# A change to a kernel

A Trainium2 kernel in raw Bass. Each change is traced through the code before it is run; then its result is given, and at the end why.

## The inputs

From the reference program:

~~~python
kernel_name = 'mk_macaron_d2_jaxref_r8_5f0de3'
~~~

The reference program's inputs, by name, type and shape:

~~~text
L0_attn_tokens: float32 [4, 512, 128]
L0_attn_norm_w: float32 [128]
L0_attn_Wq: float32 [128, 1024]
L0_attn_Wkv: float32 [128, 2048]
L0_attn_Wout: float32 [1024, 128]
L0_attn_Wg: float32 [128, 16]
L0_ffn_W1: float32 [512, 128]
L0_ffn_b1: float32 [512]
L0_ffn_W2: float32 [128, 512]
L0_ffn_b2: float32 [128]
L1_attn_ln_gamma: float32 [128]
L1_attn_ln_beta: float32 [128]
L1_attn_w_qkv: float32 [3072, 128]
L1_attn_w_out: float32 [128, 1024]
L1_attn_b_out: float32 [128]
L1_ffn_Wg: float32 [128, 8]
L1_ffn_bg: float32 [8]
L1_ffn_W1: float32 [8, 128, 512]
L1_ffn_W2: float32 [8, 512, 128]
L1_ffn_W3: float32 [8, 128, 512]
~~~

## The kernel

This version passes the check below. Parts that the changes do not touch are left out, as marked.

~~~python
import math
from contextlib import ExitStack
import concourse.bass as bass
from concourse import mybir
from concourse.bass import ds
F32 = mybir.dt.float32
F16 = mybir.dt.float16
BF16 = mybir.dt.bfloat16
I32 = mybir.dt.int32
U32 = mybir.dt.uint32
ALU = mybir.AluOpType
ACT = mybir.ActivationFunctionType
AX = mybir.AxisListType
PHASES = ("ffn", "attn0", "ffn", "moe", "attn1", "moe")
def macaron_block(nc: bass.Bass, ins, out, phases):
    tokens = ins["L0_attn_tokens"]
    NB, SEQ, D = tokens.shape
    P = 128
# ... lines 19 to 32 left out
    HB = H // P
    TOPK = 2
    PARTS = 2
    HNT = NT // PARTS
    HCH = NCH // PARTS
    HT = (TOPK * TOK // PARTS + EXPERTS * (P - 1)) // P
    ETILES = PARTS * HT
    W_UP = 64.0
    LN_EPS = 1e-5
    RMS_EPS = 2.0 ** -23
    Q_UP = W_UP * DH ** -0.5
    EXP_LIFT = 4.0
    NEG = -1e30
    assert (P, CH, 2 * DH, TPC, TPB, HB) == (128, 512, 128, 4, 4, 4) and D == P
    ctx = ExitStack()
    with ctx:
        def sb(name, shape, dt):
            return ctx.enter_context(nc.sbuf_tensor(name, shape, dt))
        def sem(name):
            return ctx.enter_context(nc.semaphore(name))
        X = sb("X", [P, NT, D], F32)
        XN = sb("XN", [P, NT, D], F32)
# ... lines 55 to 57 left out
        ident = sb("ident", [P, P], F32)
# ... lines 59 to 65 left out
        before = sb("before", [P, P], F16)
# ... lines 67 to 74 left out
        b2h = sb("b2h", [P, D], F32)
        bout = sb("bout", [P, D], F32)
# ... lines 77 to 81 left out
        F2 = sb("F2", [P, FB, D], F16)
# ... lines 83 to 89 left out
        WOh = sb("WOh", [P, PAIRS, D], F16)
        WOl = sb("WOl", [P, PAIRS, D], F16)
# ... lines 92 to 95 left out
        E1l = sb("E1l", [P, EXPERTS, H], F16)
        E3h = sb("E3h", [P, EXPERTS, H], F16)
        E3l = sb("E3l", [P, EXPERTS, H], F16)
        E2h = sb("E2h", [P, EXPERTS, HB, D], F16)
        E2l = sb("E2l", [P, EXPERTS, HB, D], F16)
        RGh = sb("RGh", [P, EXPERTS], F16)
        RGl = sb("RGl", [P, EXPERTS], F16)
        wg_in = sb("wg_in", [P, HEADS + EXPERTS], F32)
        logits = sb("logits", [P, NT, EXPERTS], F32)
        top8 = sb("top8", [P, NT, 8], F32)
        idx8 = sb("idx8", [P, NT, 8], U32)
        iota_e = sb("iota_e", [P, HNT, EXPERTS], F32)
        upto = sb("upto", [P, EXPERTS, EXPERTS], F32)
        row_no = sb("row_no", [P, P], F16)
        tile_no = sb("tile_no", [P, HT], F16)
        token_1 = sb("token_1", [P, HNT], F16)
        pad_row = sb("pad_row", [P, ETILES], F32)
        stage = sb("stage", [P, 2, 4 * H], F32)
        ARENA = 22320
        GRING = 3
        XRING = 4
        YRING = 4
        arena = sb("arena", [P, ARENA], F32)
        used = [0]
        def carve(shape, dt):
            size = math.prod(shape)
            words = size if dt in (F32, I32, U32) else size // 2
            at = used[0]
            used[0] += words
            assert used[0] <= ARENA, used[0]
            v = arena[:, at:at + words]
            if dt != F32:
                v = v.bitcast(dt)
            names = "abcdef"[:len(shape)]
            if len(shape) > 1:
                v = v.rearrange(f"p ({' '.join(names)}) -> p {' '.join(names)}",
                                **{c: s for c, s in zip(names, shape)})
            return v
        used[0] = 9248
        HH_0 = carve([2, FB, CH], F16)
        HL_0 = carve([2, FB, CH], F16)
        f_in = carve([2, FB, P], F32)
        f_low = carve([2, FB, P], F32)
        used[0] = 0
# ... lines 140 to 146 left out
        PCOLS = 1280
        walk_at = used[0]
        P32 = carve([2, PCOLS], F32)
        PH = carve([2, 2, PCOLS], F16)
        PL = carve([2, 2, PCOLS], F16)
# ... lines 152 to 163 left out
        used[0] = 18224
        Yt = carve([NCH, TOPK, TPC, D], F32)
        used[0] = 18224
# ... lines 167 to 173 left out
        at_h = carve([2, TOPK, HNT], F16)
        wh_r = carve([2, TOPK, HNT], F16)
        tile_h = carve([TOPK, HNT], F16)
        idxf = carve([TOPK, HNT], F32)
        hot = carve([TOPK, HNT, EXPERTS], F32)
        hoth = carve([HNT, EXPERTS], F16)
        prod = carve([TOPK, HNT, EXPERTS], F32)
        first = carve([TOPK, HNT], F32)
        wts = carve([4, HNT], F32)
        posf = carve([TOPK, HNT], F32)
        posi = carve([TOPK, HNT], I32)
        cnt_i = carve([2, EXPERTS], I32)
        cnt = carve([4, EXPERTS], F32)
        cum = carve([EXPERTS, EXPERTS], F32)
        tally = carve([4, EXPERTS], F32)
        offs = carve([HNT, EXPERTS], F32)
        tile_e8 = carve([HT, EXPERTS], F32)
        tile_e = carve([2, 64], F32)
        assert used[0] <= ARENA - 1024
        used[0] = ARENA - 1024
        YS = carve([YRING, D], F32)
        tile_ei = carve([64], I32)
        row_i = carve([2, ETILES], I32)
        wup = carve([ETILES], F32)
        used[0] = walk_at
        XG = carve([XRING, D], F32)
        XTt = carve([2, 2, P], F16)
        SA = carve([2, H], F32)
        GL = carve([GRING, HB, P], F16)
        G32 = carve([2, H], F32)
        GH = carve([GRING, HB, P], F16)
        ps = ctx.enter_context(nc.psum_tensor("ps", [P, 8, CH], F32))
        def scratch(bank, at, shape, dt, in_sbuf):
            v = ps[:, bank, at:at + math.prod(shape)]
            if dt != F32:
                v = v.bitcast(dt)
            names = "abcdef"[:len(shape)]
            return v.rearrange(f"p ({' '.join(names)}) -> p {' '.join(names)}",
                               **{c: n for c, n in zip(names, shape)}), in_sbuf
        idxf = scratch(0, 72, [TOPK, HNT], F32, idxf)
        hot_0 = scratch(0, 400, [HNT, EXPERTS], F32, hot[:, 0])
        tally = scratch(0, 88, [4, EXPERTS], F32, tally)
        prod = scratch(0, 128, [TOPK, HNT, EXPERTS], F32, prod)
        offs = scratch(0, 400, [HNT, EXPERTS], F32, offs)
        cum = scratch(0, 256, [EXPERTS, EXPERTS], F32, cum)
        posf = scratch(0, 320, [TOPK, HNT], F32, posf)
        posi = scratch(0, 336, [TOPK, HNT], I32, posi)
        at_i = scratch(0, 352, [2, TOPK, HNT], I32, at_i)
        cnt_i = scratch(0, 384, [2, EXPERTS], I32, cnt_i)
        rank_sb = (ps[:, 0, 0:(HNT + 1) * EXPERTS].rearrange("p (t e) -> p t e", e=EXPERTS), rank_sb)
        x_rows = [nc.dram_tensor("x_rows0", (HCH * CH, D), F32).ap(),
                  nc.dram_tensor("x_rows1", (HCH * CH, D), F32).ap()]
        y_rows = nc.dram_tensor("y_rows", (TOPK * TOK + ETILES * P, D), F32).ap()
# ... lines 227 to 303 left out
        s_r_tile = sem("r_tile")
        s_r_row = sem("r_row")
        s_r_sum = sem("r_sum")
        s_r_index = sem("r_index")
        s_r_home = sem("r_home")
        s_r_got = sem("r_got")
        s_r_wset = sem("r_wset")
        s_r_wsum = sem("r_wsum")
        s_r_weight = sem("r_weight")
        s_x_rows = [sem("x_rows0"), sem("x_rows1")]
        s_xg_in = [sem("xg_in0"), sem("xg_in1"), sem("xg_in2"), sem("xg_in3")]
        s_t_ps = sem("t_ps")
        s_t_hi = sem("t_hi")
        s_t_lo = sem("t_lo")
        s_a_ps = sem("a_ps")
        s_b_ps = sem("b_ps")
        s_a_sb = sem("a_sb")
        s_g32_rdy = sem("g32_rdy")
        s_gt_ps = sem("gt_ps")
        s_g_hi = sem("g_hi")
        s_g_lo = sem("g_lo")
        s_y_ps = sem("y_ps")
        s_y_sb = sem("y_sb")
        s_y_out = [sem("y_out0"), sem("y_out1"), sem("y_out2"), sem("y_out3")]
        s_y_got = [sem("y_got0"), sem("y_got1"), sem("y_got2"), sem("y_got3")]
        s_y_end = [[sem("y_end20"), sem("y_end21")], [sem("y_end30"), sem("y_end31")]]
        s_act_done = sem("act_done")
        def moved(m, slot, t):
            return 16 * (m * ((ETILES + XRING - 1 - slot) // XRING) + (t + XRING - 1 - slot) // XRING)
        def stepper(eng, chain):
            n = [0]
            def step(ins):
                n[0] += 1
                ins.then_inc(chain, 1)
                eng.wait_ge(chain, n[0])
            return step
        assert phases == PHASES
        wq0 = ins["L0_attn_Wq"]
        wkv0 = ins["L0_attn_Wkv"]
        wout0 = ins["L0_attn_Wout"].rearrange("(c p) n -> p c n", p=P)
        wqkv1 = ins["L1_attn_w_qkv"].rearrange("(c p) d -> p c d", p=P)
        wout1 = ins["L1_attn_w_out"]
        def staged(i):
            return stage[:, i // 2, (i % 2) * INNER:(i % 2 + 1) * INNER]
        heads = [(wq0, staged(0), WQh[:], WQl[:], Q_UP),
                 (wkv0[:, 0:INNER], staged(1), WKh[:], WKl[:], W_UP),
                 (wkv0[:, INNER:], staged(2), WVh[:], WVl[:], W_UP),
                 (wout0, staged(3).rearrange("p (c n) -> p c n", c=PAIRS), WOh[:], WOl[:], W_UP)]
        experts = []
        for w, h, l in (("L1_ffn_W1", E1h, E1l), ("L1_ffn_W3", E3h, E3l)):
# ... lines 354 to 437 left out
        def run_tiles(m, stages, carried):
            for t in range(ETILES + TLAGS[-1]):
                for f, lag in zip(stages, TLAGS):
                    if f is not None and 0 <= t - lag < ETILES:
                        f(t - lag, ETILES * m + t - lag)
                carried(m, t)
        def second_weights(i):
            bank = ps[:, 6 + i % 2, :]
            if i < 6:
                h_, l_, up = ((WQh, WQl, Q_UP), (WKh, WKl, W_UP), (WVh, WVl, W_UP))[i // 2]
# ... lines 448 to 450 left out
            return WOh[:, c:c + 4], WOl[:, c:c + 4], bank.rearrange("p (c n) -> p c n", c=4), W_UP
        block = ctx.enter_context(nc.Block())
        @block.sync
        def _(sp):
# ... lines 455 to 460 left out
            sp.dma_start(f_in[:, 0], ins["L0_ffn_W1"].rearrange("(c p) d -> p c d", p=P)).then_inc(s_f_in, 16)
            sp.dma_start(f_in[:, 1], ins["L0_ffn_W2"].rearrange("p (c f) -> p c f", c=FB)).then_inc(s_f_in, 16)
            x_in = tokens.rearrange("b (t p) d -> p (b t) d", p=P)
            for c in range(1, NCH):
                sp.dma_start(X[:, TPC * c:TPC * (c + 1), :], x_in[:, TPC * c:TPC * (c + 1), :]).then_inc(s_x_in[c], 16)
            for dst, src in small:
                sp.dma_start(dst, src, allow_slow_non_contiguous=True).then_inc(s_small_in, 16)
            for i, (src, dst, _, _, _) in enumerate(heads):
                sp.dma_start(dst, src).then_inc(s_wa_in[i], 16)
            sp.dma_start(wg_in[:, 0:HEADS], ins["L0_attn_Wg"]).then_inc(s_wa_in[4], 16)
            sp.dma_start(wg_in[:, HEADS:HEADS + EXPERTS], ins["L1_ffn_Wg"]).then_inc(s_wa_in[4], 16)
            for i, (src, hi, lo) in enumerate(experts):
                if i == 0:
                    sp.wait_ge(s_wa_lo, 2)
                elif i == 1:
                    sp.wait_ge(s_lo_pool, 2)
                else:
                    sp.wait_ge(s_lo_pool, 2 + 4 * (i - 1))
                if len(src.shape) == 4:
                    dst = stage[:, i % 2, :].rearrange("p (e c d) -> p e c d", e=4, c=HB)
                else:
                    dst = stage[:, i % 2, :].rearrange("p (e h) -> p e h", e=4)
                sp.dma_start(dst, src).then_inc(s_e_in[i % 2], 16)
            sp.wait_ge(s_lo_pool, 2 + 4 * len(experts))
            flat = stage[:].rearrange("p a b -> p (a b)")
            sp.dma_start(flat[:, 0:3 * INNER].rearrange("p (c d) -> p c d", d=D), wqkv1).then_inc(s_w1_in, 16)
            sp.dma_start(flat[:, 3 * INNER:4 * INNER], wout1).then_inc(s_w1_in, 16)
            def end_loads():
                for k in range(YRING):
                    sp.wait_ge(s_y_out[k], moved(1, k, ETILES))
                for j in range(TOPK):
                    at = j * TOK + HCH * CH
                    sp.dma_start(Yt[:, HCH, j], y_rows[at:at + CH].rearrange("(p t) d -> p t d", t=TPC)
                                 ).then_inc(s_y_end[0][j], 16)
                sp.wait_ge(s_x_moe, TOPK * (NCH + HCH + 1))
                sp.dma_start(x_out[:, TPC * HCH:TPC * (HCH + 1), :], X[:, TPC * HCH:TPC * (HCH + 1), :]
                             ).then_inc(s_out_done, 16)
            def moe(n, m):
                for c in range(NCH):
                    sp.wait_ge(s_ln_xn, NORM_NO[n, c])
                    at = c % HCH * CH
                    sp.dma_start(x_rows[c // HCH][at:at + CH].rearrange("(p t) d -> p t d", t=TPC),
                                 XN[:, TPC * c:TPC * (c + 1), :]).then_inc(s_x_rows[c // HCH], 16)
                for h in range(PARTS if m == 0 else 1):
                    for k in range(YRING):
                        sp.wait_ge(s_y_out[k], moved(m, k, HT * (h + 1)))
                    for c in range(HCH * h, HCH * (h + 1)):
                        for j in range(TOPK):
                            at = j * TOK + c * CH
                            sp.dma_start(Yt[:, c, j],
                                         y_rows[at:at + CH].rearrange("(p t) d -> p t d", t=TPC)
                                         ).then_inc(s_y_got[c], 16)
                    if m == 1:
                        stored(h)
            x_out = out.rearrange("b (t p) d -> p (b t) d", p=P)
            def stored(h):
                for c in range(HCH * h, HCH * (h + 1)):
                    sp.wait_ge(s_x_moe, TOPK * (NCH + c + 1))
                    sp.dma_start(x_out[:, TPC * c:TPC * (c + 1), :], X[:, TPC * c:TPC * (c + 1), :]
                                 ).then_inc(s_out_done, 16)
            moe(3, 0)
            moe(5, 1)
            end_loads()
            sp.wait_ge(s_out_done, 16 * (NCH - 1))
            sp.wait_ge(s_act_done, 16)
        @block.gpsimd
        def _(pool):
# ... lines 528 to 530 left out
            step(g.affine_select(out=ident[:], in_=ones32[:], pattern=[[-1, P]], compare_op=ALU.is_equal, fill=0.0,
                                 base=0, channel_multiplier=1))
            g.memset(neghalf[:], -0.5)
            g.tensor_copy(identh[:], ident[:]).then_inc(s_const_pool, 1)
            g.memset(unit[:], 0.0)
            step(g.memset(b1t[:], 0.0))
            step(g.memset(unit[0:1], 1.0 / W_UP))
            g.memset(unit[32:33], 1.0 / W_UP).then_inc(s_b1_set, 1)
# ... lines 539 to 551 left out
            def base_add(n, c, row):
                pool.wait_ge(s_ln_xn, NORM_NO[n, c])
                xs = X[:, TPC * c:TPC * (c + 1), :]
                g.tensor_tensor(xs, xs, row.unsqueeze(1).broadcast_to([P, TPC, D]), ALU.add).then_inc(s_x_based, 1)
            def head_low(i):
                _, src, hi, lo, _ = heads[i]
                pool.wait_ge(s_e_up, i - 1)
                g.tensor_tensor(lo, src, hi, ALU.subtract).then_inc(s_lo_pool, 1)
            def quarter_low(q):
                src, hi, lo = quarter(q)
                pool.wait_ge(s_e_up, 2 + q + 1)
                g.tensor_tensor(lo, src, hi, ALU.subtract).then_inc(s_lo_pool, 1)
# ... lines 564 to 603 left out
            def routing_tables():
# ... lines 605 to 612 left out
                for h in range(PARTS):
# ... lines 614 to 619 left out
                step(g.tensor_copy(token_1[:], T32[:, P:P + HNT]))
                step(g.affine_select(out=upto[:], in_=upto[:], pattern=[[1, EXPERTS], [-1, EXPERTS]],
                                     compare_op=ALU.is_ge, fill=0.0, base=0, channel_multiplier=0))
            for c in range(NCH):
                rstd_of(0, c)
            pool.wait_ge(s_small_in, 16 * 6)
            step(g.tensor_scalar(b2h[:], b2h[:], 0.5, None, ALU.mult))
            base_add(0, 0, b2h[:])
            attention_set()
            base_add(0, 1, b2h[:])
            rstd_of(1, 0)
            base_add(0, 2, b2h[:])
            attention_masks()
            base_add(0, 3, b2h[:])
            head_low(2)
            def attention(a, turns=range(TURNS)):
                def body(t):
                    p, m, s, v, o = items(t)
                    if s is not None:
                        j = ITEMS * a + s
                        b = s & 1
                        for u in range(3 if s < ITEMS - 1 else 2):
                            cols = slice(UNIT_AT[u], UNIT_AT[u] + UNIT_W[u])
                            if u == 0:
                                pool.wait_ge(s_ph_act, j + 1)
                            elif s == ITEMS - 1:
                                pool.wait_ge(s_ph_last, 2 * a + 1)
                            else:
                                pool.wait_ge(s_ex_p, 3 * j + u + 1)
                                g.tensor_copy(PH[:, b, :, cols], P32[:, :, cols]).then_inc(s_ph_pool, 1)
                                pool.wait_ge(s_ph_pool, 2 * (j - a) + u)
                            g.tensor_tensor(PL[:, b, :, cols], P32[:, :, cols], PH[:, b, :, cols], ALU.subtract
                                            ).then_inc(s_pl, 1)
                    if a == 0 and t == 0:
                        step_rows()
                    if a == 0 and t == 0:
                        score_steps()
                        head_low(3)
                        routing_tables()
                    if a == 1 and t == 0:
                        x_added(1, 0)
                        x_added(1, 1)
# ... lines 662 to 690 left out
            def moe(m):
                def gather(t):
                    if t % HT == 0:
                        pool.wait_ge(s_r_index, PARTS * m + t // HT + 1)
                        pool.wait_ge(s_x_rows[t // HT], 16 * HCH * (m + 1))
                    if t >= XRING:
                        pool.wait_ge(s_t_ps, ETILES * m + t - XRING + 1)
                    g.indirect_dma_start(XG[:, t % XRING, :], None, x_rows[t // HT],
                                         bass.IndirectOffsetOnAxis(ap=row_i[:, 0, t:t + 1], axis=0)
                                         ).then_inc(s_xg_in[t % XRING], 16)
                def scatter(t):
                    if t % HT == 0:
                        pool.wait_ge(s_r_home, PARTS * m + t // HT + 1)
                    pool.wait_ge(s_y_sb, ETILES * m + t + 1)
                    g.indirect_dma_start(y_rows, bass.IndirectOffsetOnAxis(ap=row_i[:, 1, t:t + 1], axis=0),
                                         YS[:, t % YRING, :], None).then_inc(s_y_out[t % YRING], 16)
                for u in range(ETILES + OUT_LAG):
                    if u < ETILES:
# ... lines 709 to 718 left out
        def _(act):
            a_ = nc.scalar
            a_.dma_start(X[:, 0:TPC, :], tokens.rearrange("b (t p) d -> p (b t) d", p=P)[:, 0:TPC, :]).then_inc(s_x_in[0], 16)
            for r in (0, 32):
                a_.dma_start(T32[r:r + 1], ins["L0_ffn_b1"].rearrange("(a n) -> a n", a=1)).then_inc(s_b1_in, 16)
            def normed(n, c):
                act.wait_ge(s_ln_rstd, NORM_NO[n, c])
                for t in range(TPC * c, TPC * (c + 1)):
                    ins_ = a_.activation(XN[:, t, :], X[:, t, :], ACT.Identity, scale=rstd[:, t:t + 1],
                                         bias=shift[:, t:t + 1])
                ins_.then_inc(s_ln_xn, 1)
            def turned_x(n, c):
# ... lines 731 to 733 left out
                if n == 1:
                    ins_ = a_.activation(o, bank, ACT.Copy, scale=normw[:])
                elif n == 4:
                    ins_ = a_.activation(o, bank, ACT.Identity, scale=gamma[:], bias=beta[:])
                else:
                    ins_ = a_.activation(o, bank, ACT.Copy)
                ins_.then_inc(s_ln_hi, 1)
            def hidden_high(f, c, k):
# ... lines 742 to 747 left out
                a_.activation(hi, ps[:, up_bank(f, c, k), :], ACT.Relu).then_inc(s_h_hi, 1)
            def ternary(k):
                act.wait_ge(s_f_tp, k + 1)
                a_.activation((F1, F2)[k][:].rearrange("p a b -> p (a b)"), ps[:, 1 + 3 * k, :], ACT.Copy
                              ).then_inc(s_f_got, 1)
            def gate_exp(c):
                act.wait_ge(s_g_ps, c + 1)
                a_.activation(gates[:, TPC * c:TPC * (c + 1), :].rearrange("p a b -> p (a b)"),
                              ps[:, gate_bank(c), 0:TPC * HEADS], ACT.Exp, scale=-1.0 / W_UP).then_inc(s_g_exp, 1)
            def head_high(i):
                _, src, hi, _, up = heads[i]
                act.wait_ge(s_wa_in[i], 16)
                ins_ = a_.activation(hi, src, ACT.Copy, scale=up)
                if i < 2:
                    ins_.then_inc(s_wa_hi, 1)
                else:
                    a_.activation(src, src, ACT.Copy, scale=up).then_inc(s_e_up, 1)
            def quarter_high(q):
                src, hi, _ = quarter(q)
                act.wait_ge(s_e_in[q // 4 % 2], 16 * (q // 8 + 1))
                a_.activation(hi, src, ACT.Copy, scale=W_UP)
                a_.activation(src, src, ACT.Copy, scale=W_UP).then_inc(s_e_up, 1)
# ... lines 770 to 772 left out
            for r in (0, 32):
                ins_ = a_.activation(b1r[r:r + 1], T32[r:r + 1], ACT.Copy, scale=W_UP)
# ... lines 775 to 800 left out
            a_.activation(WGh[:], wg_in[:, 0:HEADS], ACT.Copy, scale=W_UP).then_inc(s_wa_hi, 1)
            a_.activation(RGh[:], wg_in[:, HEADS:HEADS + EXPERTS], ACT.Copy, scale=W_UP).then_inc(s_wa_hi, 1)
            def chosen_exp(m, h):
                w = PARTS * m + h
                act.wait_ge(s_r_exp, 2 * w + 1)
                a_.activation(wts[:, 1, :], wts[:, 0, :], ACT.Tanh, scale=0.5).then_inc(s_r_exp, 1)
            def attention(a, turns=range(TURNS)):
                base = a * ITEMS
                act.wait_ge(s_att_set, 1)
                def body(t):
                    p, m, s, v, o = items(t)
                    def exps(u):
# ... lines 813 to 816 left out
                        a_.activation(P32[:, :, UNIT_AT[u]:UNIT_AT[u] + UNIT_W[u]], ps[:, 4:6, 0:UNIT_W[u]], ACT.Exp,
                                      bias=lift[:]).then_inc(s_ex_p, 1)
                    def p_high():
# ... lines 820 to 823 left out
                        a_.activation(PH[:, s & 1, :, 0:CH], P32[:, :, 0:CH], ACT.Copy).then_inc(s_ph_act, 1)
                    def p_high_last(u):
# ... lines 826 to 828 left out
                        a_.activation(PH[:, s & 1, :, cols], P32[:, :, cols], ACT.Copy).then_inc(s_ph_last, 1)
                    def q_high():
# ... lines 831 to 834 left out
                        a_.activation(QKh[:, p % RING, 0], ps[:, qv_bank(a, p), :], ACT.Copy, scale=1.0 / W_UP).then_inc(s_q_hi, 1)
                    def k_high():
                        j = base + p
                        act.wait_ge(s_k_ps, j + 1)
                        a_.activation(QKh[:, p % RING, 1], ps[:, k_bank(a, p), :], ACT.Copy, scale=1.0 / W_UP).then_inc(s_k_hi, 1)
                    def turned_high():
# ... lines 841 to 844 left out
                        a_.activation(OTh, ps[:, 7, :], ACT.Copy).then_inc(s_oth_sb, 1)
                    def v_high():
# ... lines 847 to 850 left out
                        a_.activation(VH[:, p % RING, :, :, 0:DH],
                                      ps[:, qv_bank(a, p), :].rearrange("p (a b c) -> p a b c", a=TPB, b=2), ACT.Copy,
                                      scale=1.0 / W_UP).then_inc(s_v_hi, 1)
                    def minus_max():
# ... lines 855 to 858 left out
                        a_.activation(NM[:, m & 1], ps[:, 2, :], ACT.Copy, scale=-1.0).then_inc(s_nm_sb, 1)
# ... lines 860 to 927 left out
                        turned_x(4, 0)
                    if t == 44:
                        attention(1, range(1))
                else:
                    if t == 0:
                        normed(5, 3)
                    if t == 1:
                        turned_x(5, 3)
                    if t == 4:
                        chosen_exp(1, 1)
            def second_high(i):
                act.wait_ge(s_w_tp, i + 1)
                hi, lo, src, up = second_weights(i)
                a_.activation(hi, src, ACT.Copy, scale=up).then_inc(s_w_hi, 1)
            def moe(m):
                a_.activation(fsm[:, 1, 0:1], fsm[:, 0, 0:1], ACT.Silu)
                def token_high(t, w):
                    act.wait_ge(s_t_ps, w + 1)
                    if t >= 2:
                        act.wait_ge(s_b_ps, w - 1)
                    a_.activation(XTt[:, t % 2, 0], ps[:, 0, 0:P], ACT.Copy).then_inc(s_t_hi, 1)
                def gate(t, w):
                    if t % HT == 0:
                        act.wait_ge(s_r_weight, PARTS * m + t // HT + 1)
                    act.wait_ge(s_a_ps, w + 1)
                    if t >= 2:
                        act.wait_ge(s_g32_rdy, w - 1)
                    a_.activation(SA[:, t % 2, :], ps[:, 1, :], ACT.Silu, scale=wup[:, t:t + 1]).then_inc(s_a_sb, 1)
                def product_high(t, w):
                    act.wait_ge(s_gt_ps, w + 1)
                    if t >= GRING:
                        act.wait_ge(s_y_ps, w - GRING + 1)
                    a_.activation(GH[:, t % GRING].rearrange("p a b -> p (a b)"), ps[:, 3 + t % 2, :], ACT.Copy
                                  ).then_inc(s_g_hi, 1)
                def result(t, w):
                    k = t % YRING
                    act.wait_ge(s_y_ps, w + 1)
                    if t >= YRING:
                        act.wait_ge(s_y_out[k], moved(m, k, t))
                    a_.activation(YS[:, k, :], ps[:, 5, 0:D], ACT.Copy, scale=0.5 / W_UP).then_inc(s_y_sb, 1)
                run_tiles(m, (token_high, gate, product_high, result), carried)
            attention(0)
            moe(0)
            a_.activation(fsm[:, 1, 0:1], fsm[:, 0, 1:2], ACT.Exp)
            attention(1, range(1, TURNS))
            moe(1)
            for k in range(YRING):
                act.wait_ge(s_y_out[k], moved(1, k, ETILES))
            for j in range(TOPK):
                at = j * TOK + 3 * CH
                a_.dma_start(Yt[:, 3, j], y_rows[at:at + CH].rearrange("(p t) d -> p t d", t=TPC)
                             ).then_inc(s_y_end[1][j], 16)
            act.wait_ge(s_x_moe, TOPK * (NCH + 3 + 1))
            a_.dma_start(out.rearrange("b (t p) d -> p (b t) d", p=P)[:, TPC * 3:TPC * 4, :], X[:, TPC * 3:TPC * 4, :]
                         ).then_inc(s_act_done, 16)
            act.wait_ge(s_act_done, 16)
        @block.vector
        def _(dve):
            v_ = nc.vector
            step = stepper(dve, s_dve_step)
            def stats(n, c):
                if n == 0:
                    dve.wait_ge(s_x_in[c], 16)
                elif n in (1, 3):
                    dve.wait_ge(s_x_ffn, NCH * (n // 2) + c + 1)
                elif n == 4:
                    dve.wait_ge(s_x_moe, TOPK * (c + 1))
                else:
# ... lines 996 to 1002 left out
            def turned_x(n, c):
# ... lines 1004 to 1007 left out
                if n == 1:
                    ins_ = v_.scalar_tensor_tensor(l, src, normw[:], h, ALU.mult, ALU.subtract)
                elif n == 4:
                    step(v_.tensor_scalar(T32[:], src, gamma[:], beta[:], ALU.mult, ALU.add))
                    ins_ = v_.tensor_tensor(l, T32[:], h, ALU.subtract)
                else:
                    ins_ = v_.tensor_tensor(l, src, h, ALU.subtract)
                ins_.then_inc(s_ln_lo, 1)
            def hidden_low(f, c, k):
                u, hi, lo = hidden(f, c, k)
                dve.wait_ge(s_h_hi, u + 1)
                v_.scalar_tensor_tensor(lo, ps[:, up_bank(f, c, k), :], 0.0, hi, ALU.max, ALU.subtract
# ... lines 1020 to 1026 left out
            def head_low(i):
                _, src, hi, lo, up = heads[i]
                dve.wait_ge(s_wa_hi, i + 1)
                v_.scalar_tensor_tensor(lo, src, up, hi, ALU.mult, ALU.subtract).then_inc(s_wa_lo, 1)
# ... lines 1031 to 1034 left out
            def route(m, c):
# ... lines 1036 to 1038 left out
                v_.tensor_scalar(lg, src.rearrange("p (t e) -> p t e", t=TPC), 1.0 / W_UP, None, ALU.mult
# ... lines 1040 to 1048 left out
            def ternary(k):
                step(v_.tensor_scalar(f_low[:, k], f_in[:, k], fsm[:, k, 3:4], None, ALU.is_lt))
                v_.scalar_tensor_tensor(f_in[:, k], f_in[:, k], fsm[:, k, 2:3], f_low[:, k], ALU.is_gt, ALU.subtract
# ... lines 1052 to 1059 left out
            step(v_.tensor_scalar(fsm[:, :, 1], ps[:, 0, 0:2], 1.0 / (DFF * D), 1e-5, ALU.mult, ALU.add))
# ... lines 1061 to 1065 left out
            v_.scalar_tensor_tensor(b1r[32:33], T32[32:33], W_UP, b1r[32:33], ALU.mult, ALU.subtract).then_inc(s_b1_set, 1)
# ... lines 1067 to 1085 left out
            def gate_low():
                dve.wait_ge(s_wa_hi, 4)
                v_.scalar_tensor_tensor(WGl[:], wg_in[:, 0:HEADS], W_UP, WGh[:], ALU.mult, ALU.subtract).then_inc(s_wa_lo, 1)
                v_.scalar_tensor_tensor(RGl[:], wg_in[:, HEADS:HEADS + EXPERTS], W_UP, RGh[:], ALU.mult, ALU.subtract
# ... lines 1090 to 1099 left out
            def attention(a, turns=range(TURNS)):
# ... lines 1101 to 1103 left out
                def body(t):
# ... lines 1105 to 1120 left out
                    def q_low():
                        j, r = base + p, p % RING
                        dve.wait_ge(s_q_hi, j + 1)
                        v_.scalar_tensor_tensor(QKl[:, r, 0], ps[:, qv_bank(a, p), :], 1.0 / W_UP, QKh[:, r, 0], ALU.mult,
                                                ALU.subtract).then_inc(s_q_lo, 1)
                    def k_low():
                        j, r = base + p, p % RING
                        dve.wait_ge(s_k_hi, j + 1)
                        v_.scalar_tensor_tensor(QKl[:, r, 1], ps[:, k_bank(a, p), :], 1.0 / W_UP, QKh[:, r, 1], ALU.mult,
                                                ALU.subtract).then_inc(s_k_lo, 1)
                    def p_low_last():
                        cols = slice(UNIT_AT[2], UNIT_AT[2] + UNIT_W[2])
                        dve.wait_ge(s_ph_last, 2 * (a + 1))
                        v_.tensor_tensor(PL[:, s & 1, :, cols], P32[:, :, cols], PH[:, s & 1, :, cols], ALU.subtract
                                         ).then_inc(s_pl_last, 1)
                    def turned_low():
                        dve.wait_ge(s_oth_sb, base + o + 1)
                        v_.tensor_tensor(OTl, ps[:, 7, :], OTh, ALU.subtract).then_inc(s_otl_sb, 1)
                    def v_low():
                        r = p % RING
                        dve.wait_ge(s_v_hi, base + p + 1)
                        v_.scalar_tensor_tensor(VL[:, r].rearrange("p a b c -> p (a b) c"),
                                                ps[:, qv_bank(a, p), :].rearrange("p (a c) -> p a c", a=2 * TPB),
                                                1.0 / W_UP,
                                                VH[:, r].rearrange("p a b c -> p (a b) c")[:, :, 0:DH],
                                                ALU.mult, ALU.subtract
# ... lines 1147 to 1167 left out
                    def add_out():
# ... lines 1169 to 1175 left out
                        v_.scalar_tensor_tensor(xs, ps[:, 1, :].rearrange("p (t d) -> p t d", t=TPB), 1.0 / W_UP, xs,
# ... lines 1177 to 1240 left out
            def spread_half(m, h):
                tok = slice(HNT * h, HNT * (h + 1))
                v_.tensor_tensor(wts[:, 0, :], top8[:, tok, 1], top8[:, tok, 0], ALU.subtract).then_inc(s_r_exp, 1)
# ... lines 1244 to 1257 left out
            def counts_half(m, h):
                w = PARTS * m + h
# ... lines 1260 to 1271 left out
                step(v_.tensor_tensor(tally[h][:, 2, :], cnt[:, 2, :], tally[h][:, 1, :], ALU.subtract))
# ... lines 1273 to 1294 left out
            def index_half(m, h):
                w = PARTS * m + h
# ... lines 1297 to 1301 left out
            def tiles_half(m, h):
# ... lines 1303 to 1308 left out
                v_.tensor_copy(tile_ei[:, at], tile_e[:, 1, 0:HT]).then_inc(s_r_tile, 1)
            def weights_half(m, h):
                w = PARTS * m + h
# ... lines 1312 to 1315 left out
                step(v_.tensor_tensor(wh_r[:, 1], wts[:, 2:4, :], wh_r[:, 0], ALU.subtract))
# ... lines 1317 to 1322 left out
            def homes_half(m, h):
                w = PARTS * m + h
# ... lines 1325 to 1338 left out
                v_.tensor_scalar(wup[:, at], wrow, 1.0 / W_UP, None, ALU.mult).then_inc(s_r_weight, 1)
# ... lines 1340 to 1365 left out
            def second_low(i):
                dve.wait_ge(s_w_hi, i + 1)
                hi, lo, src, up = second_weights(i)
                v_.scalar_tensor_tensor(lo, src, up, hi, ALU.mult, ALU.subtract).then_inc(s_w_lo, 1)
# ... lines 1370 to 1400 left out
                    if t == 37:
                        x_moe(0, 0)
                    if t == 38:
                        stats(4, 0)
                    if t == 42:
                        turned_x(4, 0)
                    if t == 44:
                        attention(1, range(1))
                else:
                    if t == 1:
                        turned_x(5, 3)
                    if t == 2:
                        route(1, 3)
                    routed(1, t - 3)
                    if t in (24, 26, 28, 30):
                        x_halved(5, 1, (t - 24) // 2)
                    if t in (37, 40):
                        x_moe(1, (t - 37) // 3)
            def moe(m):
                def token_low(t, w):
                    dve.wait_ge(s_t_hi, w + 1)
                    v_.tensor_tensor(XTt[:, t % 2, 1], ps[:, 0, 0:P], XTt[:, t % 2, 0], ALU.subtract
                                     ).then_inc(s_t_lo, 1)
                def product(t, w):
                    if t % HT == 0:
                        dve.wait_ge(s_r_weight, PARTS * m + t // HT + 1)
                    dve.wait_ge(s_a_sb, w + 1)
                    dve.wait_ge(s_b_ps, w + 1)
                    if t >= 2:
                        dve.wait_ge(s_gt_ps, w - 1)
                    v_.scalar_tensor_tensor(G32[:, t % 2, :], ps[:, 2, :], wup[:, t:t + 1], SA[:, t % 2, :], ALU.mult,
                                            ALU.mult).then_inc(s_g32_rdy, 1)
                def product_low(t, w):
                    g = t % GRING
                    dve.wait_ge(s_g_hi, w + 1)
                    v_.tensor_tensor(GL[:, g].rearrange("p a b -> p (a b)"), ps[:, 3 + t % 2, :],
                                     GH[:, g].rearrange("p a b -> p (a b)"), ALU.subtract).then_inc(s_g_lo, 1)
                run_tiles(m, (token_low, product, product_low, None), carried)
            attention(0)
            moe(0)
            attention(1, range(1, TURNS))
            moe(1)
            for c in range(HCH, NCH):
# ... lines 1444 to 1451 left out
        def _(pe):
            mm = nc.tensor.matmul
            def turned_x(n, c):
                pe.wait_ge(s_ln_xn, NORM_NO[n, c])
                for i in range(TPC):
                    ins_ = nc.tensor.transpose(ps[:, tp_bank(n, c), i * P:(i + 1) * P], XN[:, TPC * c + i, :], ident[:])
                ins_.then_inc(s_ln_tp, 1)
            def split_mm(dst, sh, sl, mh, ml, inc=None):
                mm(dst, sh, mh, start=True, stop=False)
                mm(dst, sh, ml, start=False, stop=False)
                ins_ = mm(dst, sl, mh, start=False, stop=True)
# ... lines 1463 to 1478 left out
            def down(f, c):
# ... lines 1480 to 1483 left out
                for i in range(TPC):
                    for k in range(FB):
                        for part in (hi, lo):
                            ins_ = mm(ps[:, dn_bank(f, c), i * D:(i + 1) * D], part[:, k, i * P:(i + 1) * P],
# ... lines 1488 to 1508 left out
            def ternary(k):
                pe.wait_ge(s_f_tern, k + 1)
                for c in range(FB):
                    ins_ = nc.tensor.transpose(ps[:, 1 + 3 * k, c * P:(c + 1) * P], f_in[:, k, c, :], ident[:])
# ... lines 1513 to 1535 left out
            def attention(a, turns=range(TURNS)):
                base = a * ITEMS
                pe.wait_ge(s_att_set, 1)
                def body(t):
# ... lines 1540 to 1613 left out
                    def scores(u):
                        j, r = base + s, s % RING
                        if u == 0:
                            pe.wait_ge(s_nm_sb, j + 1)
                            if a == 1 and s == 0:
                                pe.wait_ge(s_y_sb, ETILES)
# ... lines 1620 to 1669 left out
                    def turn_outputs():
                        pe.wait_ge(s_o_ev, base + o + 1)
                        for i in range(TPB):
                            ins_ = nc.tensor.transpose(ps[:, 7, i * P:(i + 1) * P],
                                                       O32[:, i].rearrange("p x d -> p (x d)"), ident[:])
                        ins_.then_inc(s_ot_ps, 1)
                    def project_out():
# ... lines 1677 to 1685 left out
                        for i in range(TPB):
                            blk = slice(i * P, (i + 1) * P)
                            split_mm(ps[:, 1, i * D:(i + 1) * D], OTh[:, blk], OTl[:, blk],
# ... lines 1689 to 1728 left out
            def ranks_half(m, h):
                w = PARTS * m + h
# ... lines 1731 to 1740 left out
            def sums_half(m, h):
                w = PARTS * m + h
# ... lines 1743 to 1750 left out
            def weights_half(m, h):
                w = PARTS * m + h
# ... lines 1753 to 1765 left out
            def second_turned(i):
                if i >= 2:
                    pe.wait_ge(s_w_lo, i - 1)
                for b in range(4):
                    c = 4 * i + b
                    ins_ = nc.tensor.transpose(ps[:, 6 + i % 2, b * P:(b + 1) * P],
                                               stage[:].rearrange("p a b -> p (a b)")[:, c * P:(c + 1) * P], ident[:])
                ins_.then_inc(s_w_tp, 1)
            def carried(m, t):
# ... lines 1775 to 1793 left out
                    if t == 10:
                        pe.wait_ge(s_r_lg, 3)
                        route(0, 3)
                    routed(0, t - 11)
                    if t == 24:
                        pe.wait_ge(s_r_weight, 2)
                        pe.wait_ge(s_w1_in, 32)
                    if 24 <= t < 40 and t % 2 == 0:
                        second_turned(t // 2 - 12)
                    if t == 42:
                        pe.wait_ge(s_w_lo, 8)
                        turned_x(4, 0)
                    if t == 44:
                        attention(1, range(1))
                else:
                    if t == 1:
                        turned_x(5, 3)
                    if t == 2:
                        route(1, 3)
                    routed(1, t - 3)
            def moe(m):
                pe.wait_ge(s_r_tile, PARTS * m + 1)
                offsets = []
                def load_offsets(t):
                    _, at = nc.values_load_multi_w_load_instructions(
                        tile_ei[0:1, t:min(t + 8, HT * (t // HT + 1))], engines=(mybir.EngineType.PE,), min_val=0,
                        max_val=(EXPERTS - 1) * H,
                        skip_runtime_bounds_check_because="VectorE clamps the expert to the last one before it scales")
                    offsets.extend(at)
                load_offsets(0)
                def turned_token(t, w):
                    pe.wait_ge(s_xg_in[t % XRING], moved(m, t % XRING, t + 1))
                    if t >= 1:
                        pe.wait_ge(s_t_lo, w)
                    nc.tensor.transpose(ps[:, 0, 0:P], XG[:, t % XRING, :], ident[:]).then_inc(s_t_ps, 1)
                def up(t, w):
                    k, e = t % 2, offsets[t]
                    pe.wait_ge(s_t_lo, w + 1)
                    if t >= 1:
                        pe.wait_ge(s_a_sb, w)
                    split_mm(ps[:, 1, :], XTt[:, k, 0], XTt[:, k, 1], E1h[:].rearrange("p e h -> p (e h)")[:, ds(e, H)],
                             E1l[:].rearrange("p e h -> p (e h)")[:, ds(e, H)], s_a_ps)
                    if t >= 1:
                        pe.wait_ge(s_g32_rdy, w)
                    split_mm(ps[:, 2, :], XTt[:, k, 0], XTt[:, k, 1], E3h[:].rearrange("p e h -> p (e h)")[:, ds(e, H)],
                             E3l[:].rearrange("p e h -> p (e h)")[:, ds(e, H)], s_b_ps)
                    if t % HT % 8 == 5 and t % HT + 3 < HT:
                        load_offsets(t + 3)
                    if t == HT - 1:
                        pe.wait_ge(s_r_tile, PARTS * m + 2)
                        load_offsets(HT)
                def turned_product(t, w):
                    k = t % 2
                    pe.wait_ge(s_g32_rdy, w + 1)
                    if t >= 2:
                        pe.wait_ge(s_g_lo, w - 1)
                    for f in range(HB):
                        ins_ = nc.tensor.transpose(ps[:, 3 + k, f * P:(f + 1) * P], G32[:, k, f * P:(f + 1) * P], ident[:])
                    ins_.then_inc(s_gt_ps, 1)
                def down(t, w):
                    g, e = t % GRING, offsets[t]
                    pe.wait_ge(s_g_lo, w + 1)
                    if t >= 1:
                        pe.wait_ge(s_y_sb, w)
                    dst = ps[:, 5, 0:D]
                    for f in range(HB):
                        wh = E2h[:].rearrange("p e c d -> p (e c d)")[:, ds(e + f * D, D)]
                        wl = E2l[:].rearrange("p e c d -> p (e c d)")[:, ds(e + f * D, D)]
                        mm(dst, GH[:, g, f, :], wh, start=(f == 0), stop=False)
                        mm(dst, GH[:, g, f, :], wl, start=False, stop=False)
                        ins_ = mm(dst, GL[:, g, f, :], wh, start=False, stop=(f == HB - 1))
                    ins_.then_inc(s_y_ps, 1)
                run_tiles(m, (turned_token, up, turned_product, down), carried)
            attention(0)
            moe(0)
            attention(1, range(1, TURNS))
            moe(1)
def kernel(**inputs):
    import numpy as _np
    import concourse.bacc as _bacc
    from concourse import mybir as _mybir
    from concourse.bass_utils import run_bass_kernel_spmd as _run
    nc = _bacc.Bacc("TRN2", target_bir_lowering=False, num_devices=1)
    arrays, args = {}, {}
    for name, a in inputs.items():
        a = _np.ascontiguousarray(a)
# ... lines 1880 to 1885 left out
~~~

## The check

Each version is built for the chip and then run in the instruction-level simulator with its race detector on. The run must end, and the outputs must be finite and agree with the reference within bounds. A version can fail by a data race, a semaphore race, a deadlock, NaN or inf, wrong values, a read of memory that it has not written, or a refusal by the build. The simulator fills memory that was never written with NaN and refuses most reads of bytes that still belong to an earlier tile.

## Change 1, to the kernel above

~~~diff
--- before.py
+++ after.py
@@ -114,7 +114,7 @@
         ARENA = 22320
         GRING = 3
         XRING = 4
-        YRING = 4
+        YRING = 8
         arena = sb("arena", [P, ARENA], F32)
         used = [0]
         def carve(shape, dt):
@@ -191,7 +191,6 @@
         tile_e = carve([2, 64], F32)
         assert used[0] <= ARENA - 1024
         used[0] = ARENA - 1024
-        YS = carve([YRING, D], F32)
         tile_ei = carve([64], I32)
         row_i = carve([2, ETILES], I32)
         wup = carve([ETILES], F32)
@@ -202,6 +201,8 @@
         GL = carve([GRING, HB, P], F16)
         G32 = carve([2, H], F32)
         GH = carve([GRING, HB, P], F16)
+        used[0] = walk_at + 5 * PCOLS
+        YS = carve([YRING, D], F32)
         ps = ctx.enter_context(nc.psum_tensor("ps", [P, 8, CH], F32))
         def scratch(bank, at, shape, dt, in_sbuf):
             v = ps[:, bank, at:at + math.prod(shape)]
@@ -324,12 +325,13 @@
         s_g_lo = sem("g_lo")
         s_y_ps = sem("y_ps")
         s_y_sb = sem("y_sb")
-        s_y_out = [sem("y_out0"), sem("y_out1"), sem("y_out2"), sem("y_out3")]
+        s_y_out = [sem("y_out0"), sem("y_out1"), sem("y_out2"), sem("y_out3"), sem("y_out4"), sem("y_out5"),
+                   sem("y_out6"), sem("y_out7")]
         s_y_got = [sem("y_got0"), sem("y_got1"), sem("y_got2"), sem("y_got3")]
         s_y_end = [[sem("y_end20"), sem("y_end21")], [sem("y_end30"), sem("y_end31")]]
         s_act_done = sem("act_done")
-        def moved(m, slot, t):
-            return 16 * (m * ((ETILES + XRING - 1 - slot) // XRING) + (t + XRING - 1 - slot) // XRING)
+        def moved(m, slot, t, ring=XRING):
+            return 16 * (m * ((ETILES + ring - 1 - slot) // ring) + (t + ring - 1 - slot) // ring)
         def stepper(eng, chain):
             n = [0]
             def step(ins):
@@ -487,7 +489,7 @@
             sp.dma_start(flat[:, 3 * INNER:4 * INNER], wout1).then_inc(s_w1_in, 16)
             def end_loads():
                 for k in range(YRING):
-                    sp.wait_ge(s_y_out[k], moved(1, k, ETILES))
+                    sp.wait_ge(s_y_out[k], moved(1, k, ETILES, YRING))
                 for j in range(TOPK):
                     at = j * TOK + HCH * CH
                     sp.dma_start(Yt[:, HCH, j], y_rows[at:at + CH].rearrange("(p t) d -> p t d", t=TPC)
@@ -503,7 +505,7 @@
                                  XN[:, TPC * c:TPC * (c + 1), :]).then_inc(s_x_rows[c // HCH], 16)
                 for h in range(PARTS if m == 0 else 1):
                     for k in range(YRING):
-                        sp.wait_ge(s_y_out[k], moved(m, k, HT * (h + 1)))
+                        sp.wait_ge(s_y_out[k], moved(m, k, HT * (h + 1), YRING))
                     for c in range(HCH * h, HCH * (h + 1)):
                         for j in range(TOPK):
                             at = j * TOK + c * CH
@@ -638,6 +640,9 @@
                     if s is not None:
                         j = ITEMS * a + s
                         b = s & 1
+                        if a == 1 and s == 1:
+                            for k in range(YRING):
+                                pool.wait_ge(s_y_out[k], moved(0, k, ETILES, YRING))
                         for u in range(3 if s < ITEMS - 1 else 2):
                             cols = slice(UNIT_AT[u], UNIT_AT[u] + UNIT_W[u])
                             if u == 0:
@@ -945,7 +950,7 @@
                     act.wait_ge(s_t_ps, w + 1)
                     if t >= 2:
                         act.wait_ge(s_b_ps, w - 1)
-                    a_.activation(XTt[:, t % 2, 0], ps[:, 0, 0:P], ACT.Copy).then_inc(s_t_hi, 1)
+                    a_.activation(XTt[:, t % 2, 0], ps[:, 0, t % 2 * P:(t % 2 + 1) * P], ACT.Copy).then_inc(s_t_hi, 1)
                 def gate(t, w):
                     if t % HT == 0:
                         act.wait_ge(s_r_weight, PARTS * m + t // HT + 1)
@@ -963,8 +968,8 @@
                     k = t % YRING
                     act.wait_ge(s_y_ps, w + 1)
                     if t >= YRING:
-                        act.wait_ge(s_y_out[k], moved(m, k, t))
-                    a_.activation(YS[:, k, :], ps[:, 5, 0:D], ACT.Copy, scale=0.5 / W_UP).then_inc(s_y_sb, 1)
+                        act.wait_ge(s_y_out[k], moved(m, k, t, YRING))
+                    a_.activation(YS[:, k, :], ps[:, 5, t % 2 * D:(t % 2 + 1) * D], ACT.Copy, scale=0.5 / W_UP).then_inc(s_y_sb, 1)
                 run_tiles(m, (token_high, gate, product_high, result), carried)
             attention(0)
             moe(0)
@@ -972,7 +977,7 @@
             attention(1, range(1, TURNS))
             moe(1)
             for k in range(YRING):
-                act.wait_ge(s_y_out[k], moved(1, k, ETILES))
+                act.wait_ge(s_y_out[k], moved(1, k, ETILES, YRING))
             for j in range(TOPK):
                 at = j * TOK + 3 * CH
                 a_.dma_start(Yt[:, 3, j], y_rows[at:at + CH].rearrange("(p t) d -> p t d", t=TPC)
@@ -1419,7 +1424,7 @@
             def moe(m):
                 def token_low(t, w):
                     dve.wait_ge(s_t_hi, w + 1)
-                    v_.tensor_tensor(XTt[:, t % 2, 1], ps[:, 0, 0:P], XTt[:, t % 2, 0], ALU.subtract
+                    v_.tensor_tensor(XTt[:, t % 2, 1], ps[:, 0, t % 2 * P:(t % 2 + 1) * P], XTt[:, t % 2, 0], ALU.subtract
                                      ).then_inc(s_t_lo, 1)
                 def product(t, w):
                     if t % HT == 0:
@@ -1823,9 +1828,9 @@
                 load_offsets(0)
                 def turned_token(t, w):
                     pe.wait_ge(s_xg_in[t % XRING], moved(m, t % XRING, t + 1))
-                    if t >= 1:
-                        pe.wait_ge(s_t_lo, w)
-                    nc.tensor.transpose(ps[:, 0, 0:P], XG[:, t % XRING, :], ident[:]).then_inc(s_t_ps, 1)
+                    if t >= 2:
+                        pe.wait_ge(s_t_lo, w - 1)
+                    nc.tensor.transpose(ps[:, 0, t % 2 * P:(t % 2 + 1) * P], XG[:, t % XRING, :], ident[:]).then_inc(s_t_ps, 1)
                 def up(t, w):
                     k, e = t % 2, offsets[t]
                     pe.wait_ge(s_t_lo, w + 1)
@@ -1853,9 +1858,9 @@
                 def down(t, w):
                     g, e = t % GRING, offsets[t]
                     pe.wait_ge(s_g_lo, w + 1)
-                    if t >= 1:
-                        pe.wait_ge(s_y_sb, w)
-                    dst = ps[:, 5, 0:D]
+                    if t >= 2:
+                        pe.wait_ge(s_y_sb, w - 1)
+                    dst = ps[:, 5, t % 2 * D:(t % 2 + 1) * D]
                     for f in range(HB):
                         wh = E2h[:].rearrange("p e c d -> p (e c d)")[:, ds(e + f * D, D)]
                         wl = E2l[:].rearrange("p e c d -> p (e c d)")[:, ds(e + f * D, D)]
~~~

### Trace

1. The hunks in order.
- `YRING` 4 to 8: the result ring and its loops.
- `YS` leaves `ARENA - 1024`, so `tile_ei`, `row_i` and `wup` slide down by 512 words.
- `YS` returns at `walk_at + 5 * PCOLS`.
- `s_y_out` grows to eight semaphores; `moved` takes a ring.
- SP `end_loads` and `moe` waits use ring 8.
- Pool attention gains eight waits at `a == 1 and s == 1`.
- ACT `token_high` reads half `t % 2` of bank 0.
- ACT `result` reads half `t % 2` of bank 5.
- The ACT final waits use ring 8.
- DVE `token_low` reads half `t % 2` of bank 0.
- PE `turned_token` writes half `t % 2` of bank 0, waiting `s_t_lo >= w - 1` for t >= 2.
- PE `down` writes half `t % 2` of bank 5, waiting `s_y_sb >= w - 1` for t >= 2.

2. Where does `YS` land, in words from `walk_at`? P32 takes 2*1280 = 2560, PH 2560 (5120), PL 2560 (7680). PL slot 0 is 5120..6400 and slot 1 is 6400..7680. YS starts at 6400 and takes 8*128 = 1024, to 7424: inside PL slot 1 only. The tile buffers from `walk_at` are XG 512, XTt 256, SA 1024, GL 768, G32 1024, GH 768 = 4352, below 6400. No overlap among live tile buffers. Whether a buffer of left-out lines 152 to 163 or the second feed-forward shares those words depends on unseen lines.

3. Does `result` overwrite PL slot 1 while PE still reads it for attention 0? `result` waits `s_y_ps >= w + 1`, and PE runs `attention(0)` before `moe(0)`. MATMULs complete in program order per the Trainium skill's TensorE page, so the first `s_y_ps` increment follows the last PL read. That order holds.

4. Does attention 1 overwrite YS under an outstanding scatter? Pool writes PL with `b = s & 1`, so slot 1 is first written at s = 1, after `pool.wait_ge(s_y_out[k], moved(0, k, ETILES, YRING))`. With NT = 16, HNT = 8 and EXPERTS = 8 (rank_sb fills 72 words, and idxf starts at 72), HT = (2048 + 1016)//128 = 23 and ETILES = 46. Slot 0: (46+7)//8 = 6, value 96. Slot 5: 48//8 = 6, 96. Slot 6: 47//8 = 5, 80. Slot 7: 46//8 = 5, 80. Tiles per slot: 6 for slots 0 to 5, 5 for 6 and 7, total 46. All scatters are issued in `moe(0)` by pool itself, ahead of the main attention 1 walk. The early `range(1)` turn would matter only if it already had s = 1; `items` is left out.

5. Ring reuse in `result`: t = 8, k = 0, wait moved(0,0,8,8) = 16*(15//8) = 16, the scatter of tile 0. t = 45, k = 5: 16*((45+2)//8) = 80, five scatters (5, 13, 21, 29, 37). Correct. For m = 1, t = 0..7 has no wait, but the chain of step 4, PL slot 1, PE, `s_y_ps` orders it. SP at m = 0, h = 0: t = 23, k = 7, (23+0)//8 = 2, tiles 7 and 15. Correct. Each in-flight slot has its own semaphore.

6. The slid arrays: `tile_ei` is 64 words from 21296, `row_i` 92, `wup` 46. Yt ends at 18224 + 4096 = 22320, and its chunk 3 is 21296..22320. They were in `Yt[:, 3]` and still are, now in its j = 0 half instead of j = 1. SP loads chunk 3 only after all `y_out` counts; a complete scatter implies its index and scale were used. Routing of m = 1 must follow the additions from chunk 3; those lines are largely left out, but attention 1 on that chunk depends on them.

7. Now bank 0. A bank is 512 fp32, and `ps[:, 0, 0:128]` and `ps[:, 0, 128:256]` are two column ranges of the same bank over all four quadrants. The old line `pe.wait_ge(s_t_lo, w)` for t >= 1 held the transpose of tile t until DVE had finished reading tile t - 1. The new one waits `w - 1`, finishing only tile t - 2. For m = 0, t = 1: no `s_t_lo` wait at all in `turned_token`. For t = 20: `s_t_lo >= 19`, so tiles 0 to 18 are read and tile 19 may still be under ACT `token_high` or DVE `token_low`.

8. Does another wait bring tile t - 1 in? `s_xg_in` only tells that the gather landed, and gather t waits `s_t_ps` of tile t - 4. On PE, `up(t')` waits `s_t_lo >= w' + 1`. `run_tiles` calls `turned_token(t)` before `up(t - lag)`. With lag 0, `up(t - 1)` would precede `turned_token(t)` and close the matter; with lag 1 or more, the last `up` before it is t - 2 or older, giving `s_t_lo >= w - 1` only. TLAGS is left out. The printed old wait would be idle under lag 0, which speaks for a lag of at least 1.

9. Under that lag: PE transposes tile 1 into columns 128..255 while ACT reads columns 0..127 of bank 0 for tile 0, and then DVE does. The Trainium skill's PSUM page says that a TensorE write and a ScalarE or VectorE access to one bank and quadrant at once raise PSUM_COLLISION even at disjoint columns. Column halves do not separate them. ACT reading tile t + 1 beside DVE `token_low` of tile t is a second such pair: `token_high(t+1)` waits `s_t_ps` and `s_b_ps >= w(t+1) - 1`, which covers only tile t - 1, so nothing puts it after `s_t_lo` of tile t.

10. Bank 5 likewise. `down(t)` writes half t % 2 and now waits `s_y_sb >= w - 1`, so `result(t - 1)` may still be reading the other half. `s_g_lo >= w + 1` goes back to ACT `product_high(t)`. With equal lags for the last two ACT stages, `result(t - 1)` was issued before it; with a larger lag for `result`, it is issued after it, and no order exists. The lags are unseen, so this pair is possible rather than shown.

11. Accumulation in bank 5: does `start` of tile t damage tile t - 1? It clears bits, not data, over the bank, and the group of t - 1 has stopped earlier on PE. Values stay intact, as far as accumulation goes. The columns 128..255 of bank 0 also held `prod` of routing half 0; its last use is in left-out lines.

12. Weighing: the ring of eight, its counts and its new place hold in the printed lines. What does not hold is the removed one-tile exclusion on banks 0 and 5, replaced by halves of one bank. First met would be bank 0 at tile 1 of the first expert phase: the PE transpose against the read of tile 0 by ACT or DVE. A data race by bank conflict is forecast; the main doubt is the unseen TLAGS.

Verdict before the run: it fails with a data race (chance of passing: 17 in 100).

### Result

The version failed with a data race.

~~~text
PsumBankConflict: PSUM bank conflict (core 0): PE WRITE(ps) and the earlier Activation READ(ps) both use PSUM bank 0, partitions 0-31, and nothing orders them: the earlier instruction is Activation instruction #453 and engine PE is only synchronized with Activation instructions through #451.
Prior Instruction I-2966 : ACT Activation wait:S[t_ps]>=1 out=[dt.float16@arena_set+17472:[[44640, 128], [1, 128]]] in=[dt.float32@ps_set:[[4096, 128], [1, 128]], 0, 1, 0] func=ActivationFunctionType.Copy  update:S[t_hi]++1
Current Instruction I-15450 :  PE Matmult wait:S[xg_in1]>=16 out=[dt.float32@ps_set+128:[[4096, 128], [1, 128]]] in=[dt.float32@ident_set:[[128, 128], [1, 128]], dt.float32@arena_set+8352:[[22320, 128], [1, 128]]] start_tensor_calc=True stop_tensor_calc=True is_transpose=True tile_size=(128, 128) tile_position=(0, 0)  update:S[t_ps]++1
~~~

## Trying a fix

Steps 7 to 9 found it: I-2966 is `token_high` of tile 0 (`S[t_ps]>=1`), I-15450 the transpose of tile 1 (`xg_in1`, `ps_set+128`), both in bank 0. One-tile waits must return; other printed banks are taken. `down` (step 10) shares the slip on bank 5.

~~~diff
--- before.py
+++ after.py
@@ -1829,6 +1829,6 @@
                 def turned_token(t, w):
                     pe.wait_ge(s_xg_in[t % XRING], moved(m, t % XRING, t + 1))
-                    if t >= 2:
-                        pe.wait_ge(s_t_lo, w - 1)
+                    if t >= 1:
+                        pe.wait_ge(s_t_lo, w)
                     nc.tensor.transpose(ps[:, 0, t % 2 * P:(t % 2 + 1) * P], XG[:, t % XRING, :], ident[:]).then_inc(s_t_ps, 1)
                 def up(t, w):
@@ -1859,6 +1859,6 @@
                     g, e = t % GRING, offsets[t]
                     pe.wait_ge(s_g_lo, w + 1)
-                    if t >= 2:
-                        pe.wait_ge(s_y_sb, w - 1)
+                    if t >= 1:
+                        pe.wait_ge(s_y_sb, w)
                     dst = ps[:, 5, t % 2 * D:(t % 2 + 1) * D]
                     for f in range(HB):
~~~

Each transpose now follows `token_low` of the tile before, which itself follows `token_high`; `token_high` of the next tile is ordered too through `s_t_ps`. Each `down` follows the previous `result`. The counts are those of the passing kernel, so no new deadlock is expected. The column halves and the ring of eight stay. The remaining risk is a fault hidden so far: `YS` sharing words with a left-out buffer, or the slid index arrays against `Yt`. Chance of passing: 84 in 100.

The patched version passed the check.

The run confirms the `s_t_lo` cure on bank 0; the patched version was not run on a chip. The PE-against-reader overlap is given up, so alternating column halves now serve nothing. The `s_y_sb` wait was not tested alone. "other printed banks are taken" is not shown: the printed tile stages never use banks 6 and 7. `second_turned` does for a part of the first expert phase, and the banks of much of the other carried work are in left-out lines, so whether a second bank is free cannot be told from the printed code.

## Why change 1 failed

The deciding rule comes from the message and the Trainium skill's PSUM page: engines exclude each other by bank and quadrant, so disjoint columns do not help. Before the change, `if t >= 1: pe.wait_ge(s_t_lo, w)` protected the bank, as `token_low` itself waits `s_t_hi`. A chip is harmed too whenever the accesses overlap: `PSUM_COLLISION`, status 1004, and mostly wrong data for the reader. Chip: not run.

The trace in hindsight. The forecast was right. Step 7 decided it ("no `s_t_lo` wait at all in `turned_token`" at t = 1), and step 9 supplied the bank rule.

Step 6 is incomplete in "SP loads chunk 3 only after all `y_out` counts": that holds for m = 0, but for m = 1 ACT loads it, by `a_.dma_start(Yt[:, 3, j]`, after its own waits on all `s_y_out`.

The other numbers recount correctly: 4352 words of tile buffers, YS at 6400 to 7424, HT 23, ETILES 46, counts 96 and 80.

Steps 2, 4, 6, 8, 10 and 11 lean on left-out lines. The result settles step 8's doubt: no other wait orders tile 1. Step 10's bank 5 pair stays unproved; the patched version excludes it, since `down` waits `s_y_sb >= w` from t = 1 on. Step 9's ACT and DVE pair is also gone there: `s_t_ps` of tile t + 1 now follows `s_t_lo` of tile t.

To carry over. When a PSUM buffer is doubled by splitting one bank into column halves and the producer's wait is relaxed by one tile, check whether other waits still keep any two engines' accesses to that bank apart: TensorE's write against the ScalarE or VectorE read of the other half, and a ScalarE read against a VectorE read. Separate columns do not, because the exclusion is by bank and quadrant.
